# A change to a kernel

A Trainium2 kernel in Tile. Each change is traced through the code before it is run; then its result is given, and at the end why.

## The inputs

The reference program's inputs, by name, type and shape:

~~~text
x: float32 [2, 512, 1024]
ctx_4096: float32 [2, 1024, 1024]
L0_attn_Wq: float32 [1024, 1024]
L0_attn_Wk: float32 [1024, 256]
L0_attn_Wv: float32 [1024, 256]
L0_attn_Wo: float32 [1024, 1024]
L0_xattn_x1_scale: float32 [1]
L0_xattn_x1_zp: float32 [1]
L0_xattn_x2_scale: float32 [1]
L0_xattn_x2_zp: float32 [1]
L0_ffn_weight: float32 [1024, 1024]
L0_ffn_bias: float32 [1024]
~~~

## The kernel

This version passes the check below.

~~~python
from contextlib import ExitStack
import math
import concourse.bass as bass
import concourse.tile as tile
from concourse import mybir
from concourse.masks import make_identity
from concourse._compat import with_exitstack
F32 = mybir.dt.float32
F16 = mybir.dt.float16
BF16 = mybir.dt.bfloat16
I32 = mybir.dt.int32
I16 = mybir.dt.int16
U8 = mybir.dt.uint8
AF = mybir.ActivationFunctionType
ALU = mybir.AluOpType
AX = mybir.AxisListType
PSUM = bass.MemoryType.PSUM
ET = mybir.EngineType
ORDERED = {ET.PE, ET.Activation, ET.DVE, ET.Pool}
B, T, D = 2, 512, 1024
T_ = T
LEAD = 5
ZERO, LN0, LN1, LNP, LNQ = 51.0, 2.5, 18.0, 3.3, 3.4
V0T = (22, 24, 26, 28)
XT = (-9, -8, -7, -6)
V1T = (39, 43, 47, 50)
WD = 1.05
ZB = 36
MB = -12
LNH = (1, 0)
NS = 12
AW, R0, RA, RH, RL = 8.0, 8.9, 11.6, 12.8, 13.9
TB, TC = 19.0, 35.0
SPL, TRN, ROW = 11.3, 12.2, 12.5
PVT = (9.6, 10.8, 12.2, 13.0)
ADD = ((1, 13.0), (2, 15.9), (3, 18.0))
SUM = 21.3
FIN = (22.0, 22.7, 25.0, 26.0, 28.0, 28.9, 30.0)
NT = T // 128
KT = D // 128
NH, NKV, HD = 32, 8, 32
GS = NH // NKV
EPS = 1e-5
NEG = -3.0e38
@with_exitstack
def layer_kernel(
    ctx: ExitStack,
    tc: tile.TileContext,
    x: bass.AP,
    cx: bass.AP,
    wq: bass.AP,
    wk: bass.AP,
    wv: bass.AP,
    wo: bass.AP,
    s1: bass.AP,
    z1: bass.AP,
    s2: bass.AP,
    z2: bass.AP,
    fwt: bass.AP,
    fb: bass.AP,
    cosd: bass.AP,
    sind: bass.AP,
    out: bass.AP,
):
    nc = tc.nc
    V, A, G, PE = nc.vector, nc.scalar, nc.gpsimd, nc.tensor
    A.preload_act_table_set("natural_log_exp_and_others")
    cnt = [0]
    def mk(pool, shape, dt, tag, **k):
        cnt[0] += 1
        return pool.tile(list(shape), dt, tag=tag, name=f"{tag}_{cnt[0]}", **k)
    const = ctx.enter_context(tc.tile_pool(name="const", bufs=1))
    small = ctx.enter_context(tc.tile_pool(name="small", bufs=4))
    big = ctx.enter_context(tc.tile_pool(name="big", bufs=1))
    ps_s = ctx.enter_context(tc.tile_pool(name="ps_s", bufs=2, space=PSUM))
    ps_t = ctx.enter_context(tc.tile_pool(name="ps_t", bufs=2, space=PSUM))
    ps_v = ctx.enter_context(tc.tile_pool(name="ps_v", bufs=3, space=PSUM))
    ps_a = ctx.enter_context(tc.tile_pool(name="ps_a", bufs=1, space=PSUM))
    rawp = ctx.enter_context(tc.tile_pool(name="rawp", bufs=4))
    wp = ctx.enter_context(tc.tile_pool(name="wp", bufs=6))
    identf = mk(const, [128, 128], F32, "identf")
    make_identity(nc, identf)
    ident16 = mk(const, [128, 128], F16, "ident16")
    V.tensor_copy(ident16, identf)
    identb = mk(const, [128, 128], BF16, "identb")
    V.tensor_copy(identb, identf)
    ones = mk(const, [128, 128], F32, "ones")
    V.memset(ones, 1.0)
    onesb = mk(const, [128, 128], BF16, "onesb")
    V.memset(onesb, 1.0)
    nmask = mk(const, [128, 128], BF16, "nmask")
    V.memset(nmask, 0.0)
    G.affine_select(nmask, nmask, pattern=[[-1, 128]], compare_op=ALU.is_ge, fill=NEG, base=0, channel_multiplier=1)
    cosb = mk(const, [128, T], F32, "cosb")
    sinb = mk(const, [128, T], F32, "sinb")
    ctxT = [mk(big, [128, 2, KT, T], F16, f"ctx{b}") for b in range(B)]
    def rstd_of(mv, n=128):
        v = mk(small, [128, 1], F32, "rs_v")
        V.tensor_scalar(v, mv[:, 1:2], EPS, None, ALU.add)
        ln = mk(small, [128, 1], F32, "rs_ln")
        A.activation(ln, v, AF.Ln)
        y = mk(small, [128, 1], F32, "rs_y")
        A.activation(y, ln, AF.Exp, scale=-0.5)
        t = mk(small, [128, 1], F32, "rs_t")
        V.tensor_tensor(t, y, y, ALU.mult)
        V.scalar_tensor_tensor(t, t, -0.5, v, ALU.mult, ALU.mult)
        r = mk(small, [128, 1], F32, "rs_r")
        V.scalar_tensor_tensor(r, t, 1.5, y, ALU.add, ALU.mult)
        return r
    def stats(xt):
        st = mk(small, [128, 2, 6], F32, "bnst")
        for i in range(2):
            V.bn_stats(st[:, i, :], xt[:, i * 512:(i + 1) * 512])
        mv = mk(small, [128, 2], F32, "bnmv")
        V.bn_aggr(mv, st)
        return mv, rstd_of(mv)
    def wload(src):
        sv = src.rearrange("(k p) n -> p k n", p=128)
        raws = []
        for h in range(2):
            raw = mk(rawp, [128, 4, 256], F32, "raw")
            nc.sync.dma_start(out=raw, in_=sv[:, 4 * h:4 * h + 4, :])
            raws.append(raw)
        return raws
    def wsplit_at(T, src, wf, done, n=128, dt=1.0, eng=None, lo_t=None, lead=5.0):
        st = {}
        kk = 512 // n
        np_ = KT // kk
        def load():
            if n == 256:
                st["raws"] = wload(src())
            else:
                raw = mk(rawp, [128, KT, n], F32, "raw")
                nc.sync.dma_start(out=raw, in_=src().rearrange("(k p) n -> p k n", p=128))
                st["raws"] = [raw]
        def raw_(i):
            m = np_ // len(st["raws"])
            return st["raws"][i // m][:, (i % m) * kk:(i % m + 1) * kk, :]
        def out_(j, i):
            return st["w"][j][:, i * kk:(i + 1) * kk, :]
        def square(i):
            if i == 0:
                st["w"] = wf()
                st["ss"] = mk(small, [128, np_], F32, f"w_ss{np_}", bufs=2)
            A.activation(out_(0, i), raw_(i), AF.Square, accum_out=st["ss"][:, i:i + 1])
        def total():
            st["tot"] = mk(ps_s, [128, 512], F32, "s")
            PE.matmul(st["tot"][:, 0:np_], lhsT=ones, rhs=st["ss"], start=True, stop=True)
        def clamp():
            n2 = st["n2"] = mk(small, [128, 1], F32, "w_n2", bufs=2)
            V.tensor_reduce(n2, st["tot"][:, 0:np_], AX.X, ALU.add)
            V.tensor_scalar(n2, n2, 1e-36, 1e38, ALU.max, ALU.min)
        def root():
            ln = mk(small, [128, 1], F32, "w_ln", bufs=2)
            A.activation(ln, st["n2"], AF.Ln)
            st["p"] = mk(small, [128, 1], F32, "w_p", bufs=2)
            A.activation(st["p"], ln, AF.Exp, scale=-0.5)
        def power():
            cnt[0] += 1
            p2 = st["p2"] = const.tile([128, 1], F32, tag=f"w_p2_{cnt[0]}", name=f"w_p2_{cnt[0]}")
            V.tensor_scalar(p2.bitcast(I32), st["p"].bitcast(I32), 0x7F800000, None, ALU.bitwise_and)
            st["sg"] = mk(small, [128, 1], F32, "w_sg", bufs=2)
            V.tensor_scalar(st["sg"], p2, 16384.0, None, ALU.mult)
            done(p2)
        def high(i):
            if eng is None:
                A.activation(out_(0, i), raw_(i), AF.Copy, scale=st["sg"])
            elif eng is V:
                V.tensor_scalar(out_(0, i), raw_(i), st["sg"], None, ALU.mult)
            else:
                G.tensor_scalar(raw_(i), raw_(i), st["sg"], 1.0, ALU.mult, ALU.mult)
                V.tensor_copy(out_(0, i), raw_(i))
        def low(i):
            if eng is G:
                G.tensor_tensor(out_(1, i), raw_(i), out_(0, i), ALU.subtract)
            else:
                V.scalar_tensor_tensor(out_(1, i), raw_(i), st["sg"], out_(0, i), ALU.mult, ALU.subtract)
        at_(T - lead, load)
        for i in range(np_):
            at_(T + dt * i, lambda i=i: square(i))
        e = T + dt * (np_ - 1)
        at_(e + dt + 0.4, total)
        at_(e + dt + 0.6, clamp)
        at_(e + dt + 0.9, root)
        at_(e + dt + 1.2, power)
        for i in range(np_):
            at_(e + dt + 1.5 + dt * i, lambda i=i: high(i))
            at_(e + dt + 2.1 + dt * i if lo_t is None else lo_t[i], lambda i=i: low(i))
    def mm3(ps, wh, wl, ah, al, kt, nk, wside):
        pairs = ((wh, ah), (wl, ah), (wh, al)) if wside else ((ah, wh), (al, wh), (ah, wl))
        for i, (l, r) in enumerate(pairs):
            PE.matmul(ps, lhsT=l, rhs=r, start=(kt == 0 and i == 0), stop=(kt == nk - 1 and i == 2))
    ev = []
    def at_(t, fn):
        ev.append((t, len(ev), fn))
    def flush(end=None):
        todo = sorted((e for e in ev if end is None or e[0] < end), key=lambda v: v[:2])
        ev[:] = [e for e in ev if end is not None and e[0] >= end]
        for _, _, fn in todo:
            fn()
    woT = []
    so = [None] * 4
    def wo_prep(T, h, c, lo_t=None):
        n = 2 * h + c
        cs = slice(c * 256, (c + 1) * 256)
        def half():
            if len(woT) == h:
                woT.append(mk(xnp, [128, 2, KT, 512], F16, "big16"))
            return woT[h][:, 0, :, cs], woT[h][:, 1, :, cs]
        def done(p):
            s = so[n] = const.tile([128, 1], F32, tag=f"so{n}", name=f"so{n}")
            V.tensor_tensor(s, p, wsc["v"], ALU.mult)
            V.reciprocal(s, s)
            V.tensor_scalar(s, s, 2.0 ** -24, None, ALU.mult)
        wsplit_at(T, lambda: wo[:, n * 256:(n + 1) * 256], half, done, n=256, lo_t=lo_t)
    wsc = {}
    sc = mk(const, [128, 4], F32, "sc")
    inv = mk(const, [128, 2], F32, "inv")
    cc = mk(const, [128, 2], F32, "cc")
    cu = mk(const, [128, 2], U8, "cu")
    rr = mk(const, [128, 2], F32, "rr")
    ncc = mk(const, [128, 2], F32, "ncc")
    s12 = mk(const, [128, 4], F32, "s12")
    def scalars():
        for i, a in enumerate((s1, z1, s2, z2)):
            nc.sync.dma_start(out=sc[:, i:i + 1], in_=a.partition_broadcast(128))
        for i in range(2):
            V.reciprocal(inv[:, i:i + 1], sc[:, 2 * i:2 * i + 1])
            V.tensor_copy(cu[:, i:i + 1], sc[:, 2 * i + 1:2 * i + 2])
            V.tensor_copy(cc[:, i:i + 1], cu[:, i:i + 1])
            V.tensor_tensor(rr[:, i:i + 1], sc[:, 2 * i + 1:2 * i + 2], cc[:, i:i + 1], ALU.subtract)
        V.tensor_scalar(ncc, cc, -1.0, None, ALU.mult)
        V.tensor_tensor(s12[:, 0:1], sc[:, 0:1], sc[:, 2:3], ALU.mult)
        V.scalar_tensor_tensor(s12[:, 1:2], rr[:, 0:1], -1.0, s12[:, 0:1], ALU.mult, ALU.mult)
        V.scalar_tensor_tensor(s12[:, 2:3], rr[:, 1:2], -1.0, s12[:, 0:1], ALU.mult, ALU.mult)
        V.tensor_tensor(s12[:, 3:4], rr[:, 0:1], rr[:, 1:2], ALU.mult)
        V.scalar_tensor_tensor(s12[:, 3:4], s12[:, 3:4], float(D), s12[:, 0:1], ALU.mult, ALU.mult)
    NTI = B * NT
    x2s = {}
    tl_st = [{} for _ in range(NTI)]
    def wo_half(i, h, T=None, pool=None, tag="v", wd=WD):
        b, tt = divmod(i, NT)
        st = tl_st[i]
        cols = slice(tt * 128, (tt + 1) * 128)
        pool = ps_v if pool is None else pool
        def begin():
            if h == 0:
                st["xr"] = mk(rawp, [128, D], F32, "raw")
                nc.sync.dma_start(out=st["xr"], in_=x[b, cols, :])
                if b == 0:
                    st["x1"] = mk(wp, [128, D], F32, "w_hl")
                else:
                    if tt == 0:
                        x2s[b] = mk(big, [128, NT, D], F32, "ctx0")
                    st["x1"] = x2s[b][:, tt, :]
        def mm(k):
            if k == 0:
                st["ps", h] = mk(pool, [128, 512], F32, tag)
            mm3(st["ps", h], woT[h][:, 0, k, :], woT[h][:, 1, k, :], ctxT[b][:, 0, k, cols], ctxT[b][:, 1, k, cols], k, KT, False)
        def evac():
            for j in range(2):
                js = slice(h * 512 + j * 256, h * 512 + (j + 1) * 256)
                V.scalar_tensor_tensor(st["x1"][:, js], st["ps", h][:, j * 256:(j + 1) * 256], so[2 * h + j], st["xr"][:, js], ALU.mult, ALU.add)
        if T is None:
            begin()
            for k in range(KT):
                mm(k)
            evac()
            return
        at_(T - 4, begin)
        for k in range(KT):
            at_(T + wd * k, lambda k=k: mm(k))
        at_(T + wd * KT, evac)
    def t_wo(i):
        b, tt = divmod(i, NT)
        st = tl_st[i]
        if "x1" not in st:
            for h in range(2):
                wo_half(i, h)
        st["rt"] = mk(const, [128, 1], F32, f"rt{i}")
        mv, r = stats(st["x1"])
        a1 = mk(small, [128, 2], F32, "a1")
        V.tensor_tensor(a1[:, 0:1], r, inv[:, 0:1], ALU.mult)
        V.tensor_tensor(a1[:, 1:2], mv[:, 0:1], a1[:, 0:1], ALU.mult)
        V.tensor_tensor(a1[:, 1:2], sc[:, 1:2], a1[:, 1:2], ALU.subtract)
        q1u = mk(t1, [128, D], U8, "q8", bufs=2)
        V.tensor_scalar(q1u, st["x1"], a1[:, 0:1], a1[:, 1:2], ALU.mult, ALU.add)
        q1 = mk(t1, [128, D], BF16, "q16", bufs=2)
        rs = mk(small, [128, 1], F32, "rsum")
        A.activation(q1, q1u, AF.Identity, bias=ncc[:, 0:1], accum_out=rs)
        V.tensor_scalar(st["rt"], rs, s12[:, 2:3], s12[:, 3:4], ALU.mult, ALU.add)
        tp = mk(ps_s, [128, KT, 128], BF16, "s")
        for k in range(KT):
            PE.transpose(tp[:, k, :], q1[:, k * 128:(k + 1) * 128], identb)
        if i % 2 == 0:
            st["q1T2"] = mk(wp, [128, 2, KT, 128], BF16, "w_hl")
        st["q1T"] = tl_st[i - i % 2]["q1T2"][:, i % 2]
        A.activation(st["q1T"], tp, AF.Copy)
    xnp = ctx.enter_context(tc.tile_pool(name="xnp", bufs=2))
    with ExitStack() as at:
        kvp = at.enter_context(tc.tile_pool(name="kvp", bufs=1))
        qsp = at.enter_context(tc.tile_pool(name="qsp", bufs=4))
        rp = at.enter_context(tc.tile_pool(name="rp", bufs=2))
        pp = at.enter_context(tc.tile_pool(name="pp", bufs=2))
        kst = mk(kvp, [98, B, NKV, T], F16, "kst")
        vt = mk(kvp, [128, B, NT, NKV * HD], F32, "vt")
        xn = {}
        xts = {}
        def x_load(j):
            xt = xts[j] = mk(pp, [128, D], F32, "p1", bufs=2) if j % 4 < 2 else mk(qsp, [128, D], F32, "qst")
            b, tt = divmod(j, NT)
            nc.sync.dma_start(out=xt, in_=x[b, tt * 128:(tt + 1) * 128, :])
        def ln_at(T, b, tt):
            j = b * NT + tt
            cols = slice(tt * 128, (tt + 1) * 128)
            st = {}
            def a():
                if tt == 0:
                    xn[b] = mk(xnp, [128, 2, KT, T_], F16, "big16")
                s = mk(small, [128, 2, 6], F32, "bnst")
                for i in range(2):
                    V.bn_stats(s[:, i, :], xts[j][:, i * 512:(i + 1) * 512])
                st["mv"] = mk(small, [128, 2], F32, "bnmv")
                V.bn_aggr(st["mv"], s)
                st["v"] = mk(small, [128, 1], F32, "rs_v")
                V.tensor_scalar(st["v"], st["mv"][:, 1:2], EPS, None, ALU.add)
            def b_():
                ln = mk(small, [128, 1], F32, "rs_ln")
                A.activation(ln, st["v"], AF.Ln)
                st["y"] = mk(small, [128, 1], F32, "rs_y")
                A.activation(st["y"], ln, AF.Exp, scale=-0.5)
            def c():
                y, v = st["y"], st["v"]
                t = mk(small, [128, 1], F32, "rs_t")
                V.tensor_tensor(t, y, y, ALU.mult)
                V.scalar_tensor_tensor(t, t, -0.5, v, ALU.mult, ALU.mult)
                r = mk(small, [128, 1], F32, "rs_r")
                V.scalar_tensor_tensor(r, t, 1.5, y, ALU.add, ALU.mult)
                st["r"] = mk(small, [128, 1], F32, "r10")
                V.tensor_scalar(st["r"], r, 1024.0, None, ALU.mult)
            def d():
                V.tensor_scalar(xts[j], xts[j], st["mv"][:, 0:1], st["r"], ALU.subtract, ALU.mult)
            def e():
                st["hi"] = mk(rp, [128, D], F16, ("ro_n", "ro_y")[tt % 2], bufs=1)
                if LNH[b]:
                    A.copy(st["hi"], xts[j])
                else:
                    V.tensor_copy(st["hi"], xts[j])
            def f():
                st["lo"] = mk(pp, [128, D], F16, ("p2", "p3")[tt % 2], bufs=1)
                G.tensor_tensor(st["lo"], xts[j], st["hi"], ALU.subtract)
            def g(n):
                st["tp", n] = mk(ps_t, [128, KT, 128], F16, "t")
                for k in range(KT):
                    PE.transpose(st["tp", n][:, k, :], st[n][:, k * 128:(k + 1) * 128], ident16)
            def h(n):
                if n == "hi":
                    A.activation(xn[b][:, 0, :, cols], st["tp", n], AF.Copy)
                else:
                    V.tensor_copy(xn[b][:, 1, :, cols], st["tp", n])
            for t, fn in ((0, a), (1.4, b_), (1.6, c), (2.1, d), (2.75, e), (3.3, f), (3.4, lambda: g("hi")), (4.8, lambda: h("hi")), (5.2, lambda: g("lo")), (7.4, lambda: h("lo"))):
                at_(T + t, fn)
        def rope_mul(ps, st, i):
            if i == 0:
                st["u"] = mk(rp, [128, T_], F32, "ro_u")
                st["t"] = mk(rp, [128, T_], F32, "ro_s")
            u, t = st["u"], st["t"]
            if i == 0:
                V.tensor_tensor(t[0:64, :], ps[64:128, :], sinb[64:128, :], ALU.mult)
            elif i == 1:
                V.tensor_tensor(t[64:128, :], ps[0:64, :], sinb[0:64, :], ALU.mult)
            else:
                V.tensor_tensor(u, ps, cosb, ALU.mult)
        def rope_add(st):
            G.tensor_tensor(st["u"], st["u"], st["t"], ALU.add)
        def rope_hi(st):
            st["hl"] = mk(rp, [128, 2, T], F16, "ro_hl")
            A.copy(st["hl"][:, 0, :], st["u"])
        def rope_lo(st):
            V.tensor_tensor(st["hl"][:, 1, :], st["u"], st["hl"][:, 0, :], ALU.subtract)
        def proj_at(T, dt, b, wf, pool, tag, fin, sp=1.0, steps=None):
            st = {}
            def piece(k, i):
                if k == 0 and i == 0:
                    st["ps"] = mk(pool, [128, 512], F32, tag)
                w = wf()
                l = w[0 if i != 1 else 1][:, k, :]
                r = xn[b][:, 0 if i < 2 else 1, k, :]
                PE.matmul(st["ps"], lhsT=l, rhs=r, start=(k == 0 and i == 0), stop=(k == KT - 1 and i == 2))
            def tile_(tt):
                if tt == 0:
                    st["ps"] = mk(pool, [128, 512], F32, tag)
                w = wf()
                ts = slice(tt * 128, (tt + 1) * 128)
                for k in range(KT):
                    mm3(st["ps"][:, ts], w[0][:, k, :], w[1][:, k, :], xn[b][:, 0, k, ts], xn[b][:, 1, k, ts], k, KT, True)
            if steps:
                for tt, t in enumerate(steps):
                    at_(t, lambda tt=tt: tile_(tt))
                T = steps[-1] + 1.1 - dt * KT
            else:
                for k in range(KT):
                    for i in range(3):
                        at_(T + dt * (k + i / 3), lambda k=k, i=i: piece(k, i))
            e = T + dt * KT - AW
            for i in range(3):
                at_(e + R0 + sp * i, lambda i=i: rope_mul(st["ps"], st, i))
            d = 2 * (sp - 1)
            at_(e + d + RA, lambda: rope_add(st))
            at_(e + d + RH, lambda: rope_hi(st))
            at_(e + d + RL, lambda: rope_lo(st))
            at_(e + d + RL + 0.1, lambda: fin(st["hl"]))
        def kproj_at(T, dt, b, c, sp=1.0, steps=None):
            def fin(hl):
                gs = slice(4 * c, 4 * c + 4)
                for j in range(3):
                    nc.sync.dma_start(out=kst[32 * j:32 * j + 32, b, gs, :], in_=hl[:, j // 2, :])
            proj_at(T, dt, b, lambda: W["k", c], ps_v, "v", fin, sp, steps)
        def stage_a(T, dt, u, sp=1.0, steps=None):
            g, b = units[u]
            def fin(hl):
                qst = un[u]["qst"] = mk(qsp, [98, GS, T_], F16, "qst")
                for j in range(3):
                    nc.sync.dma_start(out=qst[32 * j:32 * j + 32, :, :], in_=hl[:, j % 2, :])
            proj_at(T, dt, b, lambda: W[g], ps_a, "a", fin, sp, steps)
        def vproj_at(T, b, tt):
            st = {}
            def mm():
                st["ps"] = mk(ps_v, [128, 512], F32, "v")
                for k in range(KT):
                    cols = slice(tt * 128, (tt + 1) * 128)
                    mm3(st["ps"][:, 0:256], W["v"][0][:, k, :], W["v"][1][:, k, :], xn[b][:, 0, k, cols], xn[b][:, 1, k, cols], k, KT, False)
            at_(T, mm)
            at_(T + 2.2, lambda: A.activation(vt[:, b, tt, :], st["ps"][:, 0:256], AF.Copy, scale=2.0 ** -14))
        def stage_b(T, u, sp=1.0):
            g, b = units[u]
            st = un[u]
            st["nm"] = None
            def tile_(j, qt, n, per, h0):
                if j == 0:
                    st["nm"] = mk(small, [128, GS, NT], F32, "nm")
                ps = st["s", j] = mk(ps_s, [128, 512], F32, "s")
                pv = ps[:, 0:per * n].rearrange("p (h n) -> p h n", n=n)
                for h in range(per):
                    PE.matmul(pv[:, h, :], lhsT=st["qst"][0:96, h0 + h, qt * 128:(qt + 1) * 128], rhs=kst[0:96, b, g, 0:n], start=True, stop=False)
                    PE.matmul(pv[:, h, n - 128:n], lhsT=identb, rhs=nmask, start=False, stop=True)
            def reduce_(j, qt, n, per, h0):
                pv = st["s", j][:, 0:per * n].rearrange("p (h n) -> p h n", n=n)
                V.tensor_reduce(st["nm"][:, h0:h0 + per, qt], pv, AX.X, ALU.max, negate=True)
            def split():
                nm = st["nm"].rearrange("p a b -> p (a b)")
                r = st["r"] = mk(small, [128, 2, GS * NT], F16, "rhl")
                V.tensor_scalar(r[:, 0, :], nm, 2.0 ** -15, None, ALU.mult)
                V.scalar_tensor_tensor(r[:, 1, :], nm, 2.0 ** -15, r[:, 0, :], ALU.mult, ALU.subtract)
            def turn():
                st["tp"] = mk(ps_s, [128, 128], F16, "s")
                PE.transpose(st["tp"][0:32, :], st["r"].rearrange("p a b -> p (a b)"), ident16)
            def rows():
                rt = mk(small, [32, 128], F16, "rt")
                A.copy(rt, st["tp"][0:32, :])
                nc.sync.dma_start(out=st["qst"][96:98, :, :], in_=rt)
            j = 0
            for qt in (3, 2, 1, 0):
                n = 128 * (qt + 1)
                per = 512 // n if qt < 2 else 1
                for h0 in range(0, GS, per):
                    a = (j, qt, n, per, h0)
                    at_(T + sp * j, lambda a=a: tile_(*a))
                    at_(T + sp * j + 0.5, lambda a=a: reduce_(*a))
                    j += 1
            e = T + (sp - 1) * j
            at_(e + SPL, split)
            at_(e + TRN, turn)
            at_(e + ROW, rows)
        def stage_c(T, u):
            g, b = units[u]
            st = un[u]
            def tile_(j, kc, q0, n, per, h0):
                ps = st["t", j] = mk(ps_t, [128, 512], F32, "t")
                sv = ps[:, 0:per * n].rearrange("p (h n) -> p h n", n=n)
                for h in range(per):
                    PE.matmul(sv[:, h, :], lhsT=kst[0:98, b, g, q0:q0 + 128], rhs=st["qst"][0:98, h0 + h, q0:T_], start=True, stop=True)
            def exp_(j, kc, q0, n, per, h0):
                if h0 == 0:
                    st["p", kc] = mk(pp, [128, GS, n], F32, f"p{kc}", bufs=2 if kc < 2 else 1)
                sv = st["t", j][:, 0:per * n].rearrange("p (h n) -> p h n", n=n)
                A.activation(st["p", kc][:, h0:h0 + per, :], sv, AF.Exp, scale=W[g, "c"])
            def select(kc):
                d = st["p", kc][:, :, 0:128]
                G.affine_select(d, d, pattern=[[0, GS], [1, 128]], compare_op=ALU.is_ge, fill=0.0, base=0, channel_multiplier=-1)
            def pv(kc):
                q0 = 128 * kc
                if kc == 0:
                    st["pv"] = mk(ps_v, [128, 512], F32, "v")
                for h in range(GS):
                    PE.matmul(st["pv"][32 * h:32 * h + 32, q0:T_], lhsT=vt[:, b, kc, 32 * g:32 * g + 32], rhs=st["p", kc][:, h, :],
                              start=(kc == 0), stop=(kc == NT - 1), tile_position=(0, 32 * h))
            def add(kc):
                q0 = 128 * kc
                G.tensor_tensor(st["p", 0][:, :, q0:T_], st["p", 0][:, :, q0:T_], st["p", kc], ALU.add)
            def sums():
                st["sp"] = mk(ps_v, [128, 512], F32, "v")
                for h in range(GS):
                    PE.matmul(st["sp"][32 * h:32 * h + 32, :], lhsT=ones[:, 0:32], rhs=st["p", 0][:, h, :], start=True, stop=True, tile_position=(0, 32 * h))
            def inv_a():
                st["cn"] = mk(rp, [128, 512], F32, "ro_n", bufs=1)
                A.activation(st["cn"], st["sp"], AF.Ln)
            def inv_b():
                st["y"] = mk(rp, [128, 512], F32, "ro_y", bufs=1)
                A.activation(st["y"], st["cn"], AF.Exp, scale=-1.0)
            def n1():
                V.tensor_tensor(st["cn"], st["sp"], st["y"], ALU.mult)
            def n2():
                V.scalar_tensor_tensor(st["y"], st["cn"], -2.0, st["y"], ALU.add, ALU.mult)
            def n3():
                V.scalar_tensor_tensor(st["cn"], st["pv"], -1.0, st["y"], ALU.mult, ALU.mult)
            def hi_():
                A.copy(ctxT[b][:, 0, g, :], st["cn"])
            def lo_():
                V.tensor_tensor(ctxT[b][:, 1, g, :], st["cn"], ctxT[b][:, 0, g, :], ALU.subtract)
            j = 0
            for kc in range(NT):
                q0 = 128 * kc
                n = T_ - q0
                per = 512 // n if kc > 1 else 1
                for h0 in range(0, GS, per):
                    a = (j, kc, q0, n, per, h0)
                    at_(T + j + 0.6, lambda a=a: tile_(*a))
                    at_(T + j + 0.9, lambda a=a: exp_(*a))
                    j += 1
            for kc, t in enumerate((4.3, 8.3, 10.3, 11.3)):
                at_(T + t, lambda kc=kc: select(kc))
            for kc, t in enumerate(PVT):
                at_(T + t, lambda kc=kc: pv(kc))
            for kc, t in ADD:
                at_(T + t, lambda kc=kc: add(kc))
            at_(T + SUM, sums)
            for d, fn in zip(FIN, (inv_a, inv_b, n1, n2, n3, hi_, lo_)):
                at_(T + d, fn)
        units = [(g, 0) for g in range(LEAD)]
        for g in range(NKV):
            units.append((g, 1))
            if g + LEAD < NKV:
                units.append((g + LEAD, 0))
        un = [{} for _ in units]
        NU = len(units)
        W = {}
        VE = None
        def v_split(T, **k):
            def tile_():
                w = mk(pp, [128, 2, KT, 256], F16, "p0")
                W["v"] = (w[:, 0], w[:, 1])
                return W["v"]
            def done(p):
                wsc["v"] = p
            wsplit_at(T, lambda: wv, tile_, done, n=256, **k)
        def k_split(T, c, **k):
            def tile_():
                if c == 0:
                    W["k"] = mk(pp, [128, 2, 2, KT, 128], F16, "p0")
                W["k", c] = (W["k"][:, c, 0], W["k"][:, c, 1])
                return W["k", c]
            def done(p):
                wsc["k", c] = p
            wsplit_at(T, lambda: wk[:, c * 128:(c + 1) * 128], tile_, done, **k)
        def q_split(T, g, **k):
            def tile_():
                w = mk(wp, [128, 2, KT, 128], F16, "w_hl")
                W[g] = (w[:, 0], w[:, 1])
                return W[g]
            def done(pq):
                cs = const.tile([128, 1], F32, tag=f"cs{g}", name=f"cs{g}")
                t = mk(small, [128, 1], F32, "cst")
                V.tensor_tensor(t, pq, wsc["k", g // 4], ALU.mult)
                V.reciprocal(cs, t)
                V.tensor_scalar(cs, cs, 2.0 ** -20 / math.sqrt(HD), None, ALU.mult)
                W[g, "c"] = cs
            wsplit_at(T, lambda: wq[:, g * 128:(g + 1) * 128], tile_, done, **k)
        Z = -ZERO
        for j in range(NT):
            at_(Z + XT[j], lambda j=j: x_load(j))
            at_(Z + 9 + 2 * j, lambda j=j: x_load(j + NT))
        def tables():
            nc.sync.dma_start(out=cosb, in_=cosd)
            nc.sync.dma_start(out=sinb, in_=sind)
        at_(Z - 5, tables)
        at_(NS * NU - 20, scalars)
        for b in range(B):
            for i in range(2):
                at_(Z + 25 + 2.5 * (2 * b + i), lambda b=b, i=i: G.memset(kst[96:98, b, 4 * i:4 * i + 4], 32768.0))
        for tt in range(NT):
            ln_at(Z + LN0 + LNP * tt, 0, tt)
            ln_at(Z + LN1 + LNQ * tt, 1, tt)
        k_split(Z + 3, 0, dt=0.5, lead=11.5)
        q_split(Z + 5, 0, dt=0.5, lead=12.5)
        v_split(Z + 10, dt=0.5, lead=14.5, eng=VE)
        q_split(Z + 20, 1, dt=0.5, eng=G, lead=8)
        k_split(Z + 26, 1, dt=0.5, eng=G, lead=8)
        q_split(Z + 30, 2, dt=0.5, eng=G, lead=8)
        for tt, t in enumerate(V0T):
            vproj_at(Z + t, 0, tt)
        for tt, t in enumerate(V1T):
            vproj_at(Z + t, 1, tt)
        kproj_at(0, 0.55, 0, 0, 0.5, [Z + LN0 + LNP * tt + 8.3 for tt in range(NT)])
        stage_a(0, 0.55, 0, 0.5, [Z + LN0 + LNP * tt + 8.4 for tt in range(NT)])
        stage_a(Z + 32.6, 0.55, 1, 0.5)
        stage_b(Z + ZB, 0, 0.62)
        kproj_at(Z + 37.4, 0.55, 0, 1, 0.5)
        stage_a(Z + 42, 0.55, 2, 0.5)
        kproj_at(Z + 47, 0.55, 1, 0, 0.5)
        kproj_at(-3, 0.6, 1, 1, 0.5)
        q_split(Z + 34, 3, dt=0.5, eng=G, lead=8)
        q_split(Z + 38, 4, dt=0.5, eng=G, lead=8)
        for g in range(5, NKV):
            u = units.index((g, 0))
            q_split(NS * u - TC - 10 + 0.2, g, lo_t=(NS * u - TC - 5, NS * u - TC - 4))
        for u in range(NU):
            stage_c(NS * u, u)
            if u:
                stage_b(NS * u - TC + TB + (2 if u == 1 else 0), u)
            if u > 2:
                stage_a(NS * u - TC, AW / 8, u)
        e0 = NS * units.index((NKV - 1, 0)) - TC + AW
        wo_prep(e0 + 4.2, 0, 0, lo_t=(e0 + 12, e0 + 13, e0 + 15, e0 + 17))
        wo_prep(e0 + 16.2, 0, 1, lo_t=(e0 + 24, e0 + 25, e0 + 27, e0 + 29))
        e1 = NS * (NU - 1) - TC + AW
        wo_prep(e1 + 4.2, 1, 0)
        wo_prep(e1 + 14.2, 1, 1)
        for tt in range(NT):
            wo_half(tt, 0, e1 + 3.5 + 8.9 * tt, ps_a, "a")
        for tt in range(NT):
            wo_half(tt, 1, NS * NU + 1.5 + 4.6 * tt, ps_a, "a", 0.55)
        flush(MB)
        ms = tc.manual_schedule(engines=ORDERED)
        ms.__enter__()
        flush()
        ms.__exit__(None, None, None)
    t1 = ctx.enter_context(tc.tile_pool(name="t1", bufs=1, reuse_waits="tile"))
    tl = ctx.enter_context(tc.tile_pool(name="tl", bufs=1, reuse_waits="tile"))
    t2 = ctx.enter_context(tc.tile_pool(name="t2", bufs=1, reuse_waits="tile"))
    q2 = []
    colt = []
    def q2_prep(b, part):
        if part == 0:
            q2.append(mk(tl, [128, KT, D], BF16, f"q2_{b}"))
        q = q2[b]
        for c in (2 * part, 2 * part + 1):
            cs = slice(c * 256, (c + 1) * 256)
            for h, raw in enumerate(wload(cx[b][:, cs])):
                u = mk(t2, [128, 4, 256], U8, "cv", bufs=2)
                V.tensor_scalar(u, raw, inv[:, 1:2], sc[:, 3:4], ALU.mult, ALU.add)
                if h:
                    A.activation(q[:, 4 * h:4 * h + 4, cs], u, AF.Identity, bias=ncc[:, 1:2])
                else:
                    G.tensor_scalar(q[:, 4 * h:4 * h + 4, cs], u, ncc[:, 1:2], 1.0, ALU.add, ALU.mult)
    def q2_cols(b):
        ct = mk(tl, [128, D], F32, "colt")
        colt.append(ct)
        for h in range(2):
            hs = slice(h * 512, (h + 1) * 512)
            ps = mk(ps_a, [128, 512], F32, "a")
            for k in range(KT):
                PE.matmul(ps, lhsT=onesb, rhs=q2[b][:, k, hs], start=(k == 0), stop=(k == KT - 1))
            A.activation(ct[:, hs], ps, AF.Copy, scale=s12[:, 1:2])
    fw = mk(tl, [128, KT, D], F16, "fw")
    bq = mk(tl, [128, D], I16, "bq")
    wmx = mk(const, [128, 2, KT], F32, "wmx")
    xmx = mk(const, [128, 2, NTI], F32, "xmx")
    lim = mk(const, [128, 2], F32, "lim")
    def over(v, scale, bias, dst, i):
        for j in range(2):
            d = mk(t2, list(v.shape), BF16, "junk")
            A.activation(d, v, AF.Relu, bias=bias, scale=scale if j == 0 else -scale, accum_out=dst[:, j, i:i + 1])
    def fw_prep(part):
        if part == 0:
            V.memset(lim[:, 0:1], -63.0)
            V.memset(lim[:, 1:2], -2048.0)
            fbt = mk(rawp, [128, D], F32, "raw")
            nc.sync.dma_start(out=fbt, in_=fb.partition_broadcast(128))
            V.tensor_scalar(bq, fbt, 256.0, None, ALU.mult)
        for c in (2 * part, 2 * part + 1):
            cs = slice(c * 256, (c + 1) * 256)
            for h, raw in enumerate(wload(fwt[:, cs])):
                w16 = mk(t2, [128, 4, 256], I16, "cw", bufs=2)
                V.tensor_scalar(w16, raw, 256.0, None, ALU.mult)
                over(raw, 256.0, lim[:, 0:1], wmx, 2 * c + h)
                if h:
                    A.copy(fw[:, 4 * h:4 * h + 4, cs], w16)
                else:
                    G.tensor_copy(fw[:, 4 * h:4 * h + 4, cs], w16)
    def t_xa(i):
        b, tt = divmod(i, NT)
        st = tl_st[i]
        if i == 0:
            x2s[b] = mk(tl, [128, NT, D], F32, "x2s0")
        x2 = st["x2"] = x2s[b][:, tt, :]
        G.tensor_scalar(st["x1"], st["x1"], st["rt"], 1.0, ALU.add, ALU.mult)
        G.tensor_tensor(st["x1"], st["x1"], colt[b], ALU.add)
        for h in range(2):
            hs = slice(h * 512, (h + 1) * 512)
            ps = mk(ps_t, [128, 512], F32, "t")
            for k in range(KT):
                PE.matmul(ps, lhsT=st["q1T"][:, k, :], rhs=q2[b][:, k, hs], start=(k == 0), stop=(k == KT - 1))
            V.scalar_tensor_tensor(x2[:, hs], ps, s12[:, 0:1], st["x1"][:, hs], ALU.mult, ALU.add)
        mv, r = stats(x2)
        r8 = mk(small, [128, 1], F32, "r8")
        V.tensor_scalar(r8, r, 256.0, None, ALU.mult)
        xq = mk(t1, [128, D], I16, "q8", bufs=2)
        V.tensor_scalar(xq, x2, mv[:, 0:1], r8, ALU.subtract, ALU.mult)
        xf = mk(t1, [128, D], F16, "q16", bufs=2)
        A.copy(xf, xq)
        tp = mk(ps_s, [128, KT, 128], F16, "s")
        for k in range(KT):
            PE.transpose(tp[:, k, :], xf[:, k * 128:(k + 1) * 128], ident16)
        st["xqT"] = mk(t2, [128, KT, 128], F16, "xqT", bufs=2)
        A.activation(st["xqT"], tp, AF.Copy)
        over(xq, 1.0, lim[:, 1:2], xmx, i)
    def t_ffn(i):
        b, tt = divmod(i, NT)
        st = tl_st[i]
        ot = mk(rawp, [128, D], F32, "raw")
        for h in range(2):
            hs = slice(h * 512, (h + 1) * 512)
            ps = mk(ps_v, [128, 512], F32, "v") if h else mk(ps_a, [128, 512], F32, "a")
            for k in range(KT):
                PE.matmul(ps, lhsT=st["xqT"][:, k, :], rhs=fw[:, k, hs], start=(k == 0), stop=(k == KT - 1))
            o1 = mk(t2, [128, 512], I16, "o1", bufs=2)
            A.activation(o1, ps, AF.Copy, scale=2.0 ** -8, bias=-255.0 / 512.0)
            V.tensor_tensor(o1, o1, bq[:, hs], ALU.add)
            V.scalar_tensor_tensor(ot[:, hs], o1, 2.0 ** -8, st["x2"][:, hs], ALU.mult, ALU.add)
            if i == NTI - 1:
                nc.sync.dma_start(out=out[b, tt * 128:(tt + 1) * 128, hs], in_=ot[:, hs])
        if i < NTI - 1:
            nc.sync.dma_start(out=out[b, tt * 128:(tt + 1) * 128, :], in_=ot)
    q2_prep(0, 0)
    q2_prep(0, 1)
    for i in range(4):
        t_wo(i)
    q2_cols(0)
    t_wo(4)
    fw_prep(0)
    t_xa(0)
    t_wo(5)
    fw_prep(1)
    t_xa(1)
    t_wo(6)
    q2_prep(1, 0)
    t_xa(2)
    t_ffn(0)
    t_wo(7)
    q2_prep(1, 1)
    t_xa(3)
    t_ffn(1)
    q2_cols(1)
    for i in range(4, NTI + 2):
        if i < NTI:
            t_xa(i)
        t_ffn(i - 2)
    fl = mk(small, [128, 2], F32, "fl")
    V.tensor_reduce(fl[:, 0:1], wmx, AX.XY, ALU.max)
    V.tensor_reduce(fl[:, 1:2], xmx, AX.XY, ALU.max)
    V.tensor_scalar(fl, fl, 0.0, None, ALU.is_gt)
    fp = mk(ps_a, [128, 512], F32, "a")
    PE.matmul(fp[:, 0:2], lhsT=ones, rhs=fl, start=True, stop=True)
    fi = mk(small, [128, 1], I32, "fi")
    fs = mk(small, [128, 1], F32, "fs")
    V.tensor_reduce(fs, fp[:, 0:2], AX.X, ALU.add)
    V.tensor_copy(fi, fs)
    wide = nc.values_load(fi[0:1, 0:1], min_val=0, max_val=256)
    with tc.If(wide > 0):
        wh = mk(tl, [128, KT, D], BF16, "q2_0")
        wl = mk(tl, [128, KT, D], BF16, "q2_1")
        sA = mk(xnp, [128, 8, 512], F32, "big16")
        sB = mk(xnp, [128, 4, D], BF16, "big16")
        def wrap24(v, t, n=24):
            m = 2.0 ** n
            V.tensor_scalar(t, v, m / 2, -m, ALU.is_ge, ALU.mult)
            V.tensor_tensor(v, v, t, ALU.add)
            V.tensor_scalar(t, v, -m / 2, m, ALU.is_lt, ALU.mult)
            V.tensor_tensor(v, v, t, ALU.add)
        for c in range(4):
            cs = slice(c * 256, (c + 1) * 256)
            for h, raw in enumerate(wload(fwt[:, cs])):
                w16 = mk(t1, [128, D], I16, "q8", bufs=2)
                V.tensor_scalar(w16, raw.rearrange("p a b -> p (a b)"), 256.0, None, ALU.mult)
                ks = slice(4 * h, 4 * h + 4)
                r = mk(t2, [128, D], I16, "cw", bufs=2)
                V.tensor_scalar(r, w16, 2.0 ** -8, None, ALU.mult)
                rv_, wv_ = r.rearrange("p (a b) -> p a b", b=256), w16.rearrange("p (a b) -> p a b", b=256)
                V.tensor_copy(wh[:, ks, cs], rv_)
                V.scalar_tensor_tensor(wl[:, ks, cs], rv_, -256.0, wv_, ALU.mult, ALU.add)
        for i in range(NTI):
            b, tt = divmod(i, NT)
            x2 = x2s[b][:, tt, :]
            mv, r = stats(x2)
            r8 = mk(small, [128, 1], F32, "r8")
            V.tensor_scalar(r8, r, 256.0, None, ALU.mult)
            xq = mk(t1, [128, D], I16, "q8", bufs=2)
            V.tensor_scalar(xq, x2, mv[:, 0:1], r8, ALU.subtract, ALU.mult)
            xr_ = mk(t2, [128, D], I16, "cw", bufs=2)
            V.tensor_scalar(xr_, xq, 2.0 ** -8, None, ALU.mult)
            V.tensor_copy(sB[:, 0, :], xr_)
            V.scalar_tensor_tensor(sB[:, 1, :], xr_, -256.0, xq, ALU.mult, ALU.add)
            for j in range(2):
                tp = mk(ps_s, [128, KT, 128], BF16, "s")
                for k in range(KT):
                    PE.transpose(tp[:, k, :], sB[:, j, k * 128:(k + 1) * 128], identb)
                A.activation(sB[:, 2 + j, :], tp.rearrange("p a b -> p (a b)"), AF.Copy)
            ot = mk(rawp, [128, D], F32, "raw")
            for h in range(2):
                hs = slice(h * 512, (h + 1) * 512)
                acc = []
                for n, (j, w) in enumerate(((0, wh), (0, wl), (1, wh), (1, wl))):
                    ps = mk(ps_v, [128, 512], F32, "v") if n < 2 else mk(ps_t, [128, 512], F32, "t")
                    for k in range(KT):
                        PE.matmul(ps, lhsT=sB[:, 2 + j, k * 128:(k + 1) * 128], rhs=w[:, k, hs], start=(k == 0), stop=(k == KT - 1))
                    acc.append(ps)
                S, L, t, d = sA[:, 0, :], sA[:, 1, :], sA[:, 2, :], sA[:, 3, :]
                ri = sA[:, 4, :].bitcast(I32)
                V.tensor_scalar(ri, acc[0], 2.0 ** -16, None, ALU.mult)
                V.tensor_copy(S, ri)
                V.scalar_tensor_tensor(S, S, -65536.0, acc[0], ALU.mult, ALU.add)
                wrap24(S, t, 16)
                V.scalar_tensor_tensor(S, S, 256.0, acc[1], ALU.mult, ALU.add)
                wrap24(S, t)
                V.tensor_copy(L, acc[2])
                wrap24(L, t)
                V.tensor_tensor(S, S, L, ALU.add)
                wrap24(S, t)
                V.tensor_scalar(ri, acc[3], 2.0 ** -8, None, ALU.mult)
                V.tensor_copy(L, ri)
                V.scalar_tensor_tensor(d, L, -256.0, acc[3], ALU.mult, ALU.add)
                V.tensor_scalar(d, d, 0.0, None, ALU.is_lt)
                V.tensor_tensor(L, L, d, ALU.subtract)
                V.tensor_tensor(S, S, L, ALU.add)
                wrap24(S, t)
                o1 = mk(t2, [128, 512], I16, "o1", bufs=2)
                V.tensor_copy(o1, S)
                V.tensor_tensor(o1, o1, bq[:, hs], ALU.add)
                V.scalar_tensor_tensor(ot[:, hs], o1, 2.0 ** -8, x2[:, hs], ALU.mult, ALU.add)
            nc.sync.dma_start(out=out[b, tt * 128:(tt + 1) * 128, :], in_=ot)
def kernel(**inputs):
    import numpy as np
    import concourse.bacc as bacc
    from concourse.bass_utils import run_bass_kernel_spmd as run
    inv_freq = (np.float32(1.0) / np.power(np.float32(500000.0), np.arange(0, HD, 2, dtype=np.float32) / np.float32(HD))).astype(np.float32)
    freqs = (np.arange(T, dtype=np.float32)[:, None] * inv_freq[None, :]).astype(np.float32)
    cos = np.cos(freqs).T.astype(np.float32)
    sin = np.sin(freqs).T.astype(np.float32)
    down = np.float32(2.0 ** -14)
    cos_t = np.repeat(np.concatenate([cos, cos], 0), 4, axis=0) * down
    sin_t = np.repeat(np.concatenate([sin, -sin], 0), 4, axis=0) * down
    by_dim = lambda w: np.ascontiguousarray(np.asarray(w).reshape(D, -1, 4, HD).transpose(0, 1, 3, 2).reshape(D, -1))
    f = lambda n: np.ascontiguousarray(inputs[n])
    arrs = [
        ("x", f("x")), ("ctx", f("ctx_4096")), ("wq", by_dim(inputs["L0_attn_Wq"])), ("wk", by_dim(inputs["L0_attn_Wk"])), ("wv", f("L0_attn_Wv")),
        ("wo", f("L0_attn_Wo")), ("s1", f("L0_xattn_x1_scale")), ("z1", f("L0_xattn_x1_zp")), ("s2", f("L0_xattn_x2_scale")),
        ("z2", f("L0_xattn_x2_zp")), ("fwt", np.ascontiguousarray(np.asarray(inputs["L0_ffn_weight"]).T)), ("fb", f("L0_ffn_bias")),
        ("cos", cos_t), ("sin", sin_t),
    ]
    nc = bacc.Bacc("TRN2", target_bir_lowering=False, num_devices=1)
    arrays, args = {}, []
    for n, a in arrs:
        arrays[f"in_{n}_dram"] = a
        args.append(nc.dram_tensor(f"in_{n}_dram", a.shape, mybir.dt.from_np(a.dtype), kind="ExternalInput").ap())
    args.append(nc.dram_tensor("out_0_dram", (B, T, D), F32, kind="ExternalOutput").ap())
    with tile.TileContext(nc, schedule_with_timeline_sim=True) as tc:
        layer_kernel(tc, *args)
    r = run(nc, [arrays], core_ids=[0])
    return r.results[0]["out_0_dram"]
~~~

## The check

Each version is built for the chip and then run in the instruction-level simulator with its race detector on. The run must end, and the outputs must be finite and agree with the reference within bounds. A version can fail by a data race, a semaphore race, a deadlock, NaN or inf, wrong values, a read of memory that it has not written, or a refusal by the build. The simulator fills memory that was never written with NaN and refuses most reads of bytes that still belong to an earlier tile. Tile gives a tile its slot at its first write; tiles of one tag take their slots in the order in which the code first writes them, while other ready work may be reordered; a deadlock over slots is found when the kernel is built.

## Change 1, to the kernel above

~~~diff
--- before.py
+++ after.py
@@ -584,7 +584,6 @@
             nc.sync.dma_start(out=cosb, in_=cosd)
             nc.sync.dma_start(out=sinb, in_=sind)
         at_(Z - 5, tables)
-        at_(NS * NU - 20, scalars)
         for b in range(B):
             for i in range(2):
                 at_(Z + 25 + 2.5 * (2 * b + i), lambda b=b, i=i: G.memset(kst[96:98, b, 4 * i:4 * i + 4], 32768.0))
@@ -624,8 +623,8 @@
         wo_prep(e0 + 4.2, 0, 0, lo_t=(e0 + 12, e0 + 13, e0 + 15, e0 + 17))
         wo_prep(e0 + 16.2, 0, 1, lo_t=(e0 + 24, e0 + 25, e0 + 27, e0 + 29))
         e1 = NS * (NU - 1) - TC + AW
-        wo_prep(e1 + 4.2, 1, 0)
-        wo_prep(e1 + 14.2, 1, 1)
+        wo_prep(e1 + 4.2, 1, 0, lo_t=(e1 + 15, e1 + 18, e1 + 20, e1 + 22))
+        wo_prep(e1 + 14.2, 1, 1, lo_t=(e1 + 27, e1 + 30, e1 + 32, e1 + 34))
         for tt in range(NT):
             wo_half(tt, 0, e1 + 3.5 + 8.9 * tt, ps_a, "a")
         for tt in range(NT):
@@ -635,6 +634,7 @@
         ms.__enter__()
         flush()
         ms.__exit__(None, None, None)
+    scalars()
     t1 = ctx.enter_context(tc.tile_pool(name="t1", bufs=1, reuse_waits="tile"))
     tl = ctx.enter_context(tc.tile_pool(name="tl", bufs=1, reuse_waits="tile"))
     t2 = ctx.enter_context(tc.tile_pool(name="t2", bufs=1, reuse_waits="tile"))
~~~

### Trace

1. The hunks.
- Hunk 1 removes the timed `scalars` event at 12·16 − 20 = 172. It touches `sc`, `inv`, `cc`, `cu`, `rr`, `ncc`, `s12` in `const`.
- Hunk 2 gives `lo_t` to the two `wo_prep` calls for h = 1. It moves the `low(i)` writes of `woT[1][:, 1]` and their reads of `raw` tiles (`rawp`, bufs=4), `w_sg` (bufs=2) and the `big16` tile.
- Hunk 3 calls `scalars()` after `ms.__exit__`, outside the `kvp`/`pp` scope.

2. Constants: NU = 5 + 8 + 3 = 16. e1 = 12·15 − 35 + 8 = 153. The `units` order is (0..4,0), (0,1), (5,0), (1,1), (6,0), (2,1), (7,0), so index 10 and e0 = 120 − 27 = 93.

3. Is a scalar read before it is written? `inv`, `sc`, `ncc` and `s12` are read in `t_wo`, `q2_prep`, `q2_cols` and `t_xa`, all called after the new `scalars()` line. The first is `q2_prep(0, 0)`, reading `inv[:, 1:2]`. Inside the timed block `wo_half` reads `so`, and `done` reads `wsc["v"]`, neither of which comes from `scalars`. The tiles are in `const`, which stays open. The writer precedes every reader in trace order.

4. New times, with n = 256, kk = 2, np_ = 4, dt = 1, lead = 5.
- (1,0): T = 157.2, load 152.2, squares 157.2–160.2, e = 160.2, power 162.4, high 162.7–165.7. Old low 163.3–166.3, new low 168, 171, 173, 175.
- (1,1): T = 167.2, load 162.2, squares 167.2–170.2, power 172.4, high 172.7–175.7. New low 180, 183, 185, 187.

Each `low(i)` still follows `high(i)`, whose `out_(0, i)` it reads: 168 > 162.7, 175 > 165.7, 180 > 172.7, 187 > 175.7.

5. Do the readers of `woT[1]` come after the lows? `wo_half(tt, 1, ...)` starts at 192 + 1.5 = 193.5, so `mm(0)` comes after 187. The h = 0 halves read only `woT[0]`. All low halves are traced before their first matmul.

6. `w_sg`, bufs=2: (1,0) writes at 162.4 and is last read at 175. (1,1) writes at 172.4 into the slot of (0,1), whose last low is at e0 + 29 = 122. No further split follows, so two slots suffice.

7. `raw` slots, four of them. `wload` gives two raws: A holds pieces 0 and 1, B holds pieces 2 and 3 (m = 4 // 2 = 2). The `xr` tiles are allocated in `begin` at T − 4 for h = 0, with T = 156.5, 165.4, 174.3, 183.2. That gives xr0 at 152.5, xr1 at 161.4, xr2 at 170.3 and xr3 at 179.2. Each `xr` is read again by `evac` for h = 1, at 193.5 + 4.6·tt + 0.55·8 = 197.9, 202.5, 207.1, 211.7, so no `xr` is released before 197.9.

8. First-write order of the tag: A0, B0 (152.2), xr0 (152.5), xr1 (161.4), A1, B1 (162.2), xr2, xr3. Earlier raws were all released by 122. The first four fill the pool. A1 needs the release of A0 and B1 needs that of B0, since xr0 and xr1 are held.

9. Passing code: A0 is last read by low(1) at 164.3 and B0 by low(3) at 166.3. Both come before square(0) of (1,1) at 167.2. xr2 then takes the slot of A1 (low(1) at 174.3) before its `evac` at 174.3 + 8.4 = 182.7, so the old order resolves.

10. New code: A0 is last read by low(1) at 171 on V, and B0 by low(3) at 175 on V. These events lie after MB = −12 and so fall inside `tc.manual_schedule(engines=ORDERED)`, which contains DVE and Activation and holds their trace order. The Trainium skill, "PSUM — Partial Sum Buffer", states that the ScalarE and VectorE queues are strict FIFO.

11. Does V reach low(3) at 175 without B1? The (1,1) chain has total at e + dt + 0.4 with e = 170.2, that is 171.6, then `clamp` at 171.8 on V: `V.tensor_reduce(n2, st["tot"]...)`. `tot` comes from the matmul over `ss`, whose columns 2 and 3 come from square(2) and square(3), reading `raw_(2)` and `raw_(3)` in B1. B1's DMA needs a slot. Slots are held by xr0 and xr1 (until 197.9 or later), by A1 (in the slot of A0, held until low(1) at 183), and by B0 (until low(2) at 173 and low(3) at 175). All these releases sit on V behind `clamp` at 171.8. The cycle is: clamp waits for total, total for square(2), square(2) for B1, B1 for the slot of B0, and B0's release for low(3), which is queued behind clamp.

12. A1 may stall earlier. ACT blocks at square(0) at 167.2 until V runs low(1) at 171, and V work before 171 may need later ACT work. Either way it is the same kind of stall.

13. Weighing. The `scalars` move closes at step 3, and the data order of `woT[1]` closes at steps 4 and 5. The slot cycle of step 11 holds on every schedule that keeps V's order. The forecast is a deadlock over `raw` slots, found when the kernel is built.

Verdict before the run: it deadlocks (chance of passing: 5 in 100).

### Result

The version deadlocked.

~~~text
DeadlockException: Deadlock detected!
Tile raw_844_4015 (needed by I-4016, InstDMACopy from kernel.py::122) is waiting for a slot of tag 'raw' of pool 'rawp' (bufs=4); all of that tag's slots are held by raw_799_3829, raw_801_3837, raw_835_3983, raw_843_4013.
Tile t_878_4172 (needed by I-4173, InstMatmult from kernel.py::482) is waiting for a slot of tag 't' of pool 'ps_t' (bufs=2); all of that tag's slots are held by t_872_4146, t_876_4161.
If the tiles on a line above must be live at the same time, raise bufs= for their tag or give some of them another tag.
  line 867, in kernel: with tile.TileContext(nc, schedule_with_timeline_sim=True) as tc:
~~~

## Trying a fix

Step 11 found it: `raw_844_4015` is B1; its holders `raw_799_3829`, `raw_801_3837`, `raw_835_3983`, `raw_843_4013` are likely B0, xr0, xr1, A1. The waiting `t_878_4172` likely follows from ACT stalling. Also, xr2's `evac` at 182.7 precedes A1's release at 183. Both releases must come earlier.

~~~diff
--- before.py
+++ after.py
@@ -624,6 +624,6 @@
         wo_prep(e0 + 16.2, 0, 1, lo_t=(e0 + 24, e0 + 25, e0 + 27, e0 + 29))
         e1 = NS * (NU - 1) - TC + AW
-        wo_prep(e1 + 4.2, 1, 0, lo_t=(e1 + 15, e1 + 18, e1 + 20, e1 + 22))
-        wo_prep(e1 + 14.2, 1, 1, lo_t=(e1 + 27, e1 + 30, e1 + 32, e1 + 34))
+        wo_prep(e1 + 4.2, 1, 0, lo_t=(e1 + 11, e1 + 13, e1 + 14.5, e1 + 16))
+        wo_prep(e1 + 14.2, 1, 1, lo_t=(e1 + 24, e1 + 26, e1 + 32, e1 + 34))
         for tt in range(NT):
             wo_half(tt, 0, e1 + 3.5 + 8.9 * tt, ps_a, "a")
~~~

A0 is now released at 166, before `square(0)` at 167.2, and B0 at 169, before `square(2)` at 169.2. A1 is released at 179, before xr2's `evac` at 182.7; B1 at 187, before xr3's at 191.6. Every low still follows its high and precedes 193.5, and no tile is added. The moved `scalars()` runs unordered, but its dependencies are tracked by Tile. The remaining risk is a fault that the deadlock hid. Chance of passing: 90 in 100.

The patched version passed the check.

The run confirms that the shortened delays end the deadlock, in the check alone, since the patched version was not run on a chip. The patch cures the fault: V reaches the releases before it needs the load. It gives up part of the change, as six of the eight new `lo_t` entries come earlier. The order of `evac` at 182.7 and A1's release was mended in the same run, so the line that moves A1's release is not proven alone.

## Why change 1 failed

The rule comes from the code and the message: a slot of tag `raw` is freed only after its tile's last reader, so that reader must not be queued on V behind an instruction that depends on a load that can only take that slot. Before the change, `low(3)` at 166.3 preceded `square(0)` at 167.2, so B0 was free before V had to wait for anything computed from the next load.

On a chip. The build stops while the instructions are being ordered, so no program exists and nothing reaches a chip.

The trace in hindsight. The forecast was right. Step 11 decided it, on the slot order of steps 7 and 8, which fits the holders in the message.

Step 10 rested on `tc.manual_schedule(engines=ORDERED)` holding trace order, whose body is not printed; the deadlock agrees with that reading. The doubt of step 12, "A1 may stall earlier", is settled: the tile that waits is B1, so A1 had its slot.

The patched version keeps the moved `scalars()`, which agrees with step 3 in the simulator. Step 9 checked xr2 against A1's release for the old times only. With the new ones, `low(1)` at 183 falls behind `evac` at 182.7, by the code; no run showed that stall alone. The trace also did not foresee the stall on tag `t`.

To carry over. When a change delays the last reader of a pooled tile inside a fixed engine order, list every live tile of that tag against `bufs` at each later first write to a tile of that tag. Where no other slot comes free, check whether an instruction queued ahead of the delayed reader depends on that write, directly or through another engine.
